# A change to a kernel

A Trainium2 kernel in raw Bass. Each change is traced through the code before it is run; then its result is given, and at the end why.

## The inputs

From the reference program:

~~~python
kernel_name = 'mk_gnn_resnorm_d4_gnn_r8_202e2d'
~~~

The reference program's inputs, by name, type and shape:

~~~text
x: float32 [256, 768]
src: int32 [4096]
dst: int32 [4096]
edge_type_3: int32 [4096]
L0_gnn_query_embs: float32 [8, 64, 768]
L0_gnn_W_rel1: float32 [3, 768, 768]
L0_gnn_W_root1: float32 [768, 768]
L0_gnn_b1: float32 [768]
L0_gnn_W_rel2: float32 [3, 768, 768]
L0_gnn_W_root2: float32 [768, 768]
L0_gnn_b2: float32 [768]
L0_gnn_Wg: float32 [768, 1536]
L0_gnn_bg: float32 [768]
L0_gnn_Wq: float32 [768, 1536]
L0_gnn_bq: float32 [768]
L1_gnn_W1: float32 [768, 768]
L1_gnn_b1: float32 [768]
L1_gnn_W2: float32 [768, 768]
L1_gnn_b2: float32 [768]
L2_gnn_W: float32 [768, 768]
L2_gnn_b: float32 [768]
L3_gnn_W1: float32 [3, 768, 768]
L3_gnn_q1: float32 [768, 4]
L3_gnn_k1: float32 [768, 4]
L3_gnn_b1: float32 [768]
L3_gnn_W2: float32 [3, 768, 768]
L3_gnn_q2: float32 [768, 1]
L3_gnn_k2: float32 [768, 1]
L3_gnn_b2: float32 [768]
~~~

## The kernel

This version passes the check below. Parts that the changes do not touch are left out, as marked.

~~~python
from contextlib import ExitStack
import concourse.bass as bass
from concourse import mybir
P = 128
N = 256
NM = N // P
F = 768
FC = F // P
FH = F // 2
E = 4096
EC = E // P
R = 3
B = 8
NB = N // B
L = 64
LH = 32
NJ = 4
JS = NB // NJ
STEPS = B * JS
HEADS = (4, 1)
BANKS = 8
RAW = 3
RING = FC
HOT = 4
ATT = 4
LAG = 3
CHUNKS = (slice(0, 512), slice(512, 2 * F))
REDS = STEPS + LAG
BIG = 1e30
EPS = 1e-5
EPS_Z = 1e-16
SLOPE = 0.2
ALU = mybir.AluOpType
ACT = mybir.ActivationFunctionType
AX = mybir.AxisListType
# ... lines 36 to 40 left out
WEIGHTS = ["WgT_q"]
GATE_AT = []
# ... lines 43 to 49 left out
BY_POOL = [WEIGHTS.index(_n) for _n in ("WgT_q", "W1_1", "W2_0")]
def plan_tiles():
# ... lines 52 to 77 left out
    for k in range(2):
# ... lines 79 to 82 left out
        if k == 0:
            t += [(("att", m, h), "V") for m in range(NM) for h in range(2)]
            t += [(("hT", c), "S") for c in range(FC)]
        else:
            t += [(("out", 3, m, h), "V") for m in range(NM) for h in range(2)]
    return t
TILES = plan_tiles()
NUMBER = {name: i for i, (name, _) in enumerate(TILES)}
KIND = dict(TILES)
DRAINS = {name: sum((e == "A") == (KIND[name] == "A") for _, e in TILES[:i + 1]) for name, i in NUMBER.items()}
HIGHS = {name: sum(e == "S" for _, e in TILES[:i + 1]) for name, i in NUMBER.items()}
def build(nc, a, out):
    ctx = ExitStack()
    with ctx:
        def sem(name):
            return ctx.enter_context(nc.semaphore(name))
        def sb(name, shape, dt=F32, stack=ctx):
            return stack.enter_context(nc.sbuf_tensor(name, shape, dt))
        raw = sb("weight_raw", [P, RAW, F])
        Wr = sb("weight_split", [P, RING, 2, F], F32R)
        HA = sb("colsA", [P, 2, FC, N], F32R)
        HB = sb("colsB", [P, 2, FC, N], F32R)
        QX = sb("qi_cols", [P, 2, FC, N], F32R)
        TY = sb("y_rows", [P, NM, F])
        Hf = sb("h_cols", [P, FC, N])
        Acnt = sb("edge_counts", [P, NM, R, N])
# ... lines 109 to 114 left out
        qk = [sb(f"qk{k}", [P, FC, 2 * HEADS[k]]) for k in range(2)]
        qks = [sb(f"qk_split{k}", [P, FC, 2, 2 * HEADS[k]], F32R) for k in range(2)]
        fold = [sb(f"fold{k}", [4 * HEADS[k], 2 * HEADS[k]]) for k in range(2)]
        wqk = [sb(f"wqk{k}", [P, 2, FC, R * 2 * HEADS[k]], F32R) for k in range(2)]
        QN = sb("q_of_node", [P, NM, R * 2 * HEADS[0]])
        KT = window[0:R * 2 * HEADS[0], :]
# ... lines 121 to 147 left out
        with ExitStack() as stage:
            sb("moving_stays_1", [P, B, 2, F], F32R, stage)
            Y = sb("products", [P, 2, NM, R, F], F32R, stage)
        with ExitStack() as stage:
            U = sb("edge_scores", [P, NM, HEADS[0], R, N], F32, stage)
            PT = sb("edge_weights_T", [P, NM, HEADS[0], R, N], F32, stage)
# ... lines 154 to 159 left out
        def flat(t):
            return t[:, :, :].rearrange("p c n -> p (c n)")
# ... lines 162 to 173 left out
        ps = ctx.enter_context(nc.psum_tensor("ps", [P, BANKS, 512], F32))
        gsum = [ps[:, 3 * i:3 * i + 3, :].rearrange("p b n -> p (b n)") for i in range(2)]
        gqi = [ps[:, 6 + h, 0:FH] for h in range(2)]
        def psum(name, width, parts=P):
            return ps[0:parts, NUMBER[name] % BANKS, 0:width]
        tile_full = sem("tile_full")
        drained = {"A": sem("drained_by_act"), "V": sem("drained_by_dve")}
        raw_in = [sem(f"raw_in{s}") for s in range(RAW)]
        high_made = sem("high_made")
        low_by_pool = sem("low_by_pool")
        low_by_dve = sem("low_by_dve")
        chunks_used = sem("chunks_used")
        tile_high = sem("tile_high")
        ints_in = sem("ints_in")
# ... lines 188 to 207 left out
        prods_summed = sem("prods_summed")
# ... lines 209 to 218 left out
        AFTER = {"h0": 0, "gate0": FC, "h1": 2 * FC, "gcn": 3 * FC}
        th_ready = sem("th_ready")
        gate_scaled = sem("gate_scaled")
        gate_added = sem("gate_added")
# ... lines 223 to 239 left out
        def wait_drained(eng, *names):
            most = {}
            for name in names:
                e = "A" if KIND[name] == "A" else "V"
                most[e] = max(most.get(e, 0), DRAINS[name])
            for e, n in most.items():
                eng.wait_ge(drained[e], n)
        def wait_split(eng, n):
            i = (n - 1) // FC
            same = sum((k in BY_POOL) == (i in BY_POOL) for k in range(i))
            eng.wait_ge(low_by_pool if i in BY_POOL else low_by_dve, same * FC + (n - 1) % FC + 1)
        def wait_full(eng, name):
            eng.wait_ge(tile_full, NUMBER[name] + 1)
        def place_hg(queue, m):
            for q in range(B // NM):
                b = m * (B // NM) + q
                for part in range(2):
                    rows = hg[q * NB:(q + 1) * NB, part, m, :].bitcast(F32)
                    queue.dma_start(Mt[(2 + part) * LH:(3 + part) * LH, b, :, :].bitcast(F32),
                                    rows.unsqueeze(1).broadcast_to([NB, 2, F])).then_inc(hg_in[b], 16)
        @block.sync
        def _(sp):
            for k, name in enumerate(("dst", "src", "etype")):
                sp.dma_start(idx[:, k, :], a[name].rearrange("(p c) -> p c", p=P)).then_inc(ints_in, 16)
            loaded = [0]
            def load_until(i, chunk=0):
                while loaded[0] < min(i * FC + chunk, len(WEIGHTS) * FC):
                    j = loaded[0]
                    if j >= RAW:
                        wait_split(sp, j - RAW + 1)
                    w = a[WEIGHTS[j // FC]].rearrange("(c p) n -> p c n", p=P)
                    sp.dma_start(raw[:, j % RAW, :], w[:, j % FC, :]).then_inc(raw_in[j % RAW], 16)
                    loaded[0] += 1
            qT_rows = a["qT"].rearrange("(c p) n -> p c n", p=P)
            sp.dma_start(q_raw[:, :, :], qT_rows).then_inc(q_in, 16)
            load_until(0, RAW)
            sp.dma_start(x_raw[:, :, :], a["xT"].rearrange("(c p) n -> p c n", p=P)).then_inc(x_in, 16)
            sp.dma_start(bg_raw[:, :], a["bg"]).then_inc(small_in, 16)
            sp.dma_start(bcol[:, :, :], a["bias_cols"]).then_inc(small_in, 16)
            for k in range(2):
                sp.dma_start(qk[k][:, :, :], a[f"qk{k}"]).then_inc(small_in, 16)
            q_rows = a["q"].rearrange("(b h l) f -> b l h f", h=2, l=LH)
            def place_q(g, b, u):
                for n in range(NJ):
                    sp.dma_start(qrep[n * LH:(n + 1) * LH, u, :, :],
                                 q_rows[bass.ds(b, 1), :, :, :].rearrange("o l h f -> (o l) h f")).then_inc(
                        qrep_in[u], 16)
            for g in range(2):
                load_until(GATE_AT[g] - 1, RAW - 1)
                wait_drained(sp, ("agg", g, FC - 1))
                for u in range(2):
                    place_q(g, u, u)
                load_until(GATE_AT[g], RAW - 1)
                for m in range(NM):
                    wait_drained(sp, ("hg", g, m, 1))
                    place_hg(sp, m)
                load_until(GATE_AT[g], 2 * RAW - 1)
                with sp.Fori(1, B // 2) as i2:
                    for u in range(2):
                        sp.wait_ge(prod_ready, i2 * (4 * JS) + (4 + 2 * (STEPS * g + JS * (u - 1))))
                        place_q(g, i2 * 2 + u, u)
            load_until(GATE_AT[1] + 3, RAW - 1)
            sp.wait_ge(gate_added, FC + 1)
            sp.dma_start(xrows[:, :, :], a["x"].rearrange("(m p) f -> p m f", p=P)).then_inc(x_rows_in, 16)
            for k in range(2):
                sp.dma_start(brow[:, k, :], a[f"brow{k}"].partition_broadcast(P)).then_inc(brow_in, 16)
            load_until(WEIGHTS.index("gcn3"))
            sp.wait_ge(xplus_ready, 1)
            sp.dma_start(brow[:, 0, :], a["brow2"].partition_broadcast(P)).then_inc(brow_in, 16)
            load_until(WEIGHTS.index("W1_0"), RAW)
            sp.wait_ge(xplus_ready, 2)
            sp.dma_start(brow[:, 1, :], a["brow3"].partition_broadcast(P)).then_inc(bias1_in, 16)
            load_until(len(WEIGHTS))
            for m in range(NM):
                sp.wait_ge(x_ready, 2 * (NM * 3 + m + 1))
                sp.dma_start(out[m * P:(m + 1) * P, :], xrows[:, m, :]).then_inc(out_done, 16)
            sp.wait_ge(out_done, 16 * NM)
        @block.gpsimd
        def _(pool):
# ... lines 319 to 332 left out
            for k in range(2):
                c = slice(3 * k, 3 * k + 3)
                pool.tensor_tensor(qT[1][:, c, :], q_raw[:, c, :], qT[0][:, c, :], ALU.subtract).then_inc(q_split, 1)
                pool.wait_ge(q_split, k + 1)
            def split_weight(i):
                for c in range(FC):
                    j = i * FC + c
                    pool.wait_ge(high_made, j + 1)
                    pool.tensor_tensor(Wr[:, c, 1, :], raw[:, j % RAW, :], Wr[:, c, 0, :], ALU.subtract).then_inc(
                        low_by_pool, 1)
                    wait_split(pool, j + 1)
            split_weight(BY_POOL[0])
            pool.wait_ge(bg_high, 1)
            pool.tensor_tensor(bg[:, 1, :], bg_raw[:, :], bg[:, 0, :], ALU.subtract).then_inc(bg_split, 1)
            pool.wait_ge(bg_split, 1)
            pool.wait_ge(x_high, 1)
            pool.tensor_tensor(HB[:, 1, :, :], x_raw[:, :, :], HB[:, 0, :, :], ALU.subtract).then_inc(x_split, 1)
            wait_drained(pool, ("qg", 3, 1))
            wait_full(pool, ("AgT", 1))
# ... lines 352 to 359 left out
            for g in range(2):
# ... lines 361 to 370 left out
                pool.wait_ge(tanh_ready, FC * (g + 1))
                pool.tensor_tensor(thT, thT, Hf[:, :, :], ALU.subtract).then_inc(th_ready, 1)
                for c in range(FC):
                    pool.wait_ge(gate_scaled, FC * g + c + 1)
                    pool.tensor_tensor(alpha[:, c, :], alpha[:, c, :], Hf[:, c, :], ALU.add).then_inc(gate_added, 1)
            for k in range(3):
                pool.wait_ge(x_ready, 2 * NM * (k + 1))
                pool.wait_ge(brow_in, 16 * (2 if k < 2 else 3))
                for m in range(NM):
                    ins = pool.tensor_tensor(xplus[:, m, :], xrows[:, m, :], brow[:, k % 2, :], ALU.add)
# ... lines 381 to 385 left out
        def _(pe):
            weight = [0]
            def product(out, x, y, start, stop):
                pe.matmul(out, x[0], y[0], start=start, stop=False, skip_group_check=True)
                pe.matmul(out, x[0], y[1], start=False, stop=False, skip_group_check=True)
                return pe.matmul(out, x[1], y[0], start=False, stop=stop, skip_group_check=True)
            def parts(t, *at):
                return [t[(slice(None), part) + at] for part in range(2)]
            def acquire(name):
                i = NUMBER[name]
                if i >= BANKS:
                    wait_drained(pe, TILES[i - BANKS][0])
            def stream(name, groups, operands, ready=None, first=True, last=True):
                i = weight[0]
                assert WEIGHTS[i] == name, (WEIGHTS[i], name)
                weight[0] += 1
                for n, group in enumerate(groups):
                    for c in range(FC):
                        if n == 0:
                            if ready is not None:
                                ready(c)
                            wait_split(pe, FC * i + c + 1)
                        for tile, out in group:
                            if c == 0 and first:
                                acquire(tile)
                            x, y = operands(tile, c, [Wr[:, c, 0, :], Wr[:, c, 1, :]])
                            mm = product(out, x, y, first and c == 0, last and c == FC - 1)
                            if last and c == FC - 1:
                                mm.then_inc(tile_full, 1)
                        if n == len(groups) - 1 and not (last and c == FC - 1):
                            mm.then_inc(chunks_used, 1)
                if last:
                    pe.drain().then_inc(chunks_used, 1)
            def rows_product(name, tiles, cols, ready=None, first=True, by_rows=False):
                tiles = [(t, psum(t, FH)) for t in tiles]
                groups = [tiles[:2], tiles[2:]] if by_rows else [tiles]
                stream(name, groups,
                       lambda t, c, w: (cols(c, t[-2]), [p[:, t[-1] * FH:(t[-1] + 1) * FH] for p in w]), ready,
                       first)
            def cols_product(name, tiles, x, ready=None, first=True, last=True, by_tile=False):
                tiles = [(t, psum(t, N)) for t in tiles]
                stream(name, [[t] for t in tiles] if by_tile else [tiles],
                       lambda t, c, w: ([p[:, t[-1] * P:(t[-1] + 1) * P] for p in w], parts(x, c)), ready, first, last)
            def of(t):
                return lambda c, m: parts(t, c, slice(m * P, (m + 1) * P))
            def four(*name):
                return [name + (m, h) for m in range(NM) for h in range(2)]
            def six(*name):
                return [name + (c,) for c in range(FC)]
            def after(what):
                return lambda c: pe.wait_ge(cols_out, AFTER[what] + c + 1)
            def qk_rows(k, r):
                C = 2 * HEADS[k]
                i = weight[0]
                assert WEIGHTS[i] == f"W{k + 1}T_{r}"
                weight[0] += 1
                for c in range(FC):
                    wait_split(pe, FC * i + c + 1)
                    for h in range(2):
                        t, f = ("wq", k, r, h), slice(h * FH, (h + 1) * FH)
                        if c == 0:
                            acquire(t)
                        pe.matmul(psum(t, FH, 2 * C), qks[k][:, c, :, :].rearrange("p a c -> p (a c)"),
                                  Wr[:, c, 0, f], start=(c == 0), stop=False, skip_group_check=True)
                        mm = pe.matmul(psum(t, FH, C), qks[k][:, c, 0, :], Wr[:, c, 1, f],
                                       start=False, stop=(c == FC - 1), skip_group_check=True)
                        if c == FC - 1:
                            mm.then_inc(tile_full, 1)
                    if c < FC - 1:
                        mm.then_inc(chunks_used, 1)
                pe.drain().then_inc(chunks_used, 1)
            def qk_transposes(k):
                C = 2 * HEADS[k]
                acquire(("wqk", k))
                wait_drained(pe, ("wq", k, R - 1, 0), ("wq", k, R - 1, 1))
                for r in range(R):
                    for c in range(FC):
                        o = c * R * C + r * C
                        mm = pe.matmul(psum(("wqk", k), 512)[:, o:o + C], wq_rows[r][0:2 * C, c * P:(c + 1) * P],
                                       fold[k][:, :], start=True, stop=True)
                mm.then_inc(tile_full, 1)
            def graph_transposes():
# ... lines 468 to 482 left out
            def edge_chunk(c, u, first, last):
                pe.wait_ge(hot_ready, c + 1)
                for m in range(NM):
                    for h in range(2):
                        mm = pe.matmul(psum(("A", m, h), FH), hot[u][:, F + m * P:F + (m + 1) * P],
                                       hot[u][:, h * FH:(h + 1) * FH], start=first, stop=last,
                                       skip_group_check=True)
                mm.then_inc(hot_used, 1)
                return mm
# ... lines 492 to 512 left out
            for g in range(2):
# ... lines 514 to 530 left out
                def gate_sum(i, k):
                    if k % JS == 0:
                        pe.wait_ge(hg_placed, i * (B // NM) + (B * g + k // JS + 1))
                    for n in range(3):
                        if n < 2:
                            pe.wait_ge(prod_ready, i * STEPS + (2 * (STEPS * g + k) + 1 + n))
                        mm = pe.matmul(gsum[k % 2][:, n * 512:(n + 1) * 512], sel[:, k % JS, :],
                                       Mt_graph[:, bass.ds(i * (B // NM) + k // JS, 1), n * 512:(n + 1) * 512],
                                       start=True, stop=True)
                        if n != 1:
                            mm.then_inc(sum_ready, 1)
                def gate_reduce(k, added):
                    pe.wait_ge(halves_added, added)
                    z = P - NJ - k * NJ
                    for h in range(2):
                        mm = pe.matmul(gqi[h], window[:, z:z + P], att[:, k % ATT, 0, h * FH:(h + 1) * FH],
                                       start=(k == 0), stop=(k == STEPS // NM - 1), skip_group_check=True)
                    mm.then_inc(prods_summed, 1)
                wait_drained(pe, ("wq", g, R - 1, 0), ("wqk", g))
                pe.wait_ge(sel_made, 4)
# ... lines 551 to 568 left out
                cols_product("WqT_h", six("alpha", g), HA, last=False)
                cols_product("WqT_q", six("alpha", g), QX, lambda c: wait_drained(pe, ("qiT", g, c)), first=False,
                             by_tile=(g == 1))
            for h in range(2):
                pe.wait_ge(gate_added, FC + (h + 1) * (FC // 2))
                for m in range(NM):
                    acquire(("out", 0, m, h))
# ... lines 576 to 579 left out
            def to_cols(tiles, rows, ready):
                for m in range(NM):
                    for t in tiles:
                        c = t[-1]
                        if m == 0:
                            acquire(t)
                        if c % (FC // 2) == 0:
                            ready(m, c // (FC // 2))
                        mm = pe.transpose(psum(t, N)[:, m * P:(m + 1) * P], rows[:, m, c * P:(c + 1) * P], ident[:, :])
                        if m == NM - 1:
                            mm.then_inc(tile_full, 1)
            def x_to_cols(k):
                to_cols(six("xT", k), xrows, lambda m, h: pe.wait_ge(x_ready, 2 * (NM * k + m) + h + 1))
            def x_chunk(k):
                return lambda c: wait_drained(pe, ("xT", k, c))
# ... lines 595 to 625 left out
            for k in range(2):
                H, C = HEADS[k], 2 * HEADS[k]
                x = (HB, HA)[k]
                acquire(("KT", k))
                for c in range(FC):
                    wait_drained(pe, ("hT", c) if k else ("xT", 2, c))
                    mm = product(psum(("KT", k), N, R * C), parts(wqk[k], c), parts(x, c), c == 0, c == FC - 1)
                mm.then_inc(tile_full, 1)
# ... lines 634 to 661 left out
                for m in range(NM):
                    for h in range(2):
                        name = ("att", m, h) if k == 0 else ("out", 3, m, h)
                        acquire(name)
                        D = F // H if k == 0 else FH
                        for e in range(FH // D):
                            head = (2 * h + e) if k == 0 else 0
                            f0 = h * FH + e * D
                            for n in range(R * NM):
# ... lines 671 to 675 left out
                if k == 0:
                    to_cols([("hT", c) for c in range(FC)], yrows,
                            lambda m, h: pe.wait_ge(elu_rows, m + 1) if h == 0 else None)
        @block.scalar
        def _(act):
            def drain_copy(name, dst, src):
                wait_full(act, name)
                act.activation(dst, src, ACT.Copy).then_inc(drained["A"], 1)
            split = [0, 0]
            def split_to(i, chunk=0):
                for j in range(split[0], min(i * FC + chunk, len(WEIGHTS) * FC)):
                    act.wait_ge(raw_in[j % RAW], 16 * (j // RAW + 1))
                    if j >= RING:
                        act.wait_ge(chunks_used, j - RING + 1)
                    act.activation(Wr[:, j % RING, 0, :], raw[:, j % RAW, :], ACT.Copy).then_inc(high_made, 1)
                    split[0] = j + 1
            def split_ahead(chunk=FC - 1):
                split[1] += 1
                split_to(split[1], chunk)
            def warm(function):
                act.activation(scratch[:, :], epsc[:, :], function)
            def split_high(name, dst, src):
                wait_full(act, name)
                act.activation(dst, src, ACT.Copy).then_inc(tile_high, 1)
            def four(*name):
                return [name + (m, h) for m in range(NM) for h in range(2)]
            act.wait_ge(q_in, 16)
            for k in range(2):
                c = slice(3 * k, 3 * k + 3)
                act.activation(qT[0][:, c, :], q_raw[:, c, :], ACT.Copy).then_inc(q_high, 1)
            split_to(1)
            act.wait_ge(small_in, 16 * 4)
            act.activation(bg[:, 0, :], bg_raw[:, :], ACT.Copy).then_inc(bg_high, 1)
            act.wait_ge(x_in, 16)
            act.activation(HB[:, 0, :, :], x_raw[:, :, :], ACT.Copy).then_inc(x_high, 1)
            for m in range(NM):
                drain_copy(("A", m, 0), Acnt[:, m, :, :].rearrange("p r n -> p (r n)")[:, 0:FH], psum(("A", m, 0), FH))
# ... lines 713 to 718 left out
            for g in range(2):
                def drain_qk(r):
                    drain_copy(("wq", g, r, 0), wq_rows[r][0:4 * HEADS[g], 0:FH], psum(("wq", g, r, 0), FH, 4 * HEADS[g]))
                for r in range(R):
                    if r < R - 1:
                        split_ahead()
                        drain_qk(r)
                    if g == 0 and r == 0:
# ... lines 727 to 729 left out
                        act.wait_ge(qg_placed, 16 * 8)
                    split_ahead()
                    for t in four("Y", g, r):
                        split_high(t, Y[:, 0, t[-2], r, t[-1] * FH:(t[-1] + 1) * FH], psum(t, FH))
                if g == 0:
                    act.wait_ge(small_in, 16 * 4)
                split_ahead()
                for c in range(FC):
                    wait_full(act, ("agg", g, c))
                    act.activation(Hf[:, c, :], psum(("agg", g, c), N), ACT.Relu,
                                   bias=bcol[:, g, c:c + 1]).then_inc(drained["A"], 1)
                split_ahead()
                for t in four("hg", g):
                    split_high(t, hg[:, 0, t[-2], t[-1] * FH:(t[-1] + 1) * FH], psum(t, FH))
                split_to(GATE_AT[g], RAW - 1)
                drain_qk(R - 1)
                split_high(("wqk", g), wqk[g][:, 0, :, :].rearrange("p c n -> p (c n)"),
                           psum(("wqk", g), FC * R * 2 * HEADS[g]))
                warm(ACT.Sigmoid)
                def sigmoids(first, end):
                    with act.Fori(first // 2, end // 2) as i:
                        for k in range(2):
                            for n in range(2):
                                act.wait_ge(sum_ready, i * 4 + (2 * STEPS * g + 2 * k + n + 1))
                                v = gsum[k][:, CHUNKS[n]]
                                act.activation(v, v, ACT.Sigmoid).then_inc(sig_ready, 1)
                def drain_qi(m):
                    act.wait_ge(prods_summed, REDS * g + LAG + STEPS // NM * (m + 1))
                    for h in range(2):
                        ins = act.activation(yrows[:, m, h * FH:(h + 1) * FH], gqi[h], ACT.Copy)
                    ins.then_inc(qi_rows, 1)
                half = STEPS // NM + LAG + 1
# ... lines 762 to 764 left out
                drain_qi(1)
                for c in range(FC):
                    wait_full(act, ("qiT", g, c))
                    act.activation(thT[:, c, :], psum(("qiT", g, c), N), ACT.Tanh).then_inc(tanh_ready, 1)
                    split_high(("qiT", g, c), QX[:, 0, c, :], psum(("qiT", g, c), N))
                split_ahead(FC)
                split_ahead()
                split_ahead()
                for c in range(FC):
                    wait_full(act, ("alpha", g, c))
                    act.activation(alpha[:, c, :], psum(("alpha", g, c), N), ACT.Sigmoid,
                                   bias=bcol[:, 2, c:c + 1]).then_inc(drained["A"], 1)
            def layer_norm_std(k):
                warm(ACT.Sqrt)
                for m in range(NM):
                    act.wait_ge(var_ready, NM * k + m + 1)
                    act.activation(mv[:, m, 2:3], mv[:, m, 1:2], ACT.Sqrt, bias=epsc[:, :]).then_inc(std_ready, 1)
            def drain_x(k):
                for c in range(FC):
                    split_high(("xT", k, c), HB[:, 0, c, :], psum(("xT", k, c), N))
            def drain_gcn(k, slot):
                split_ahead()
                for t in four("Yg", k):
                    split_high(t, Yg[:, 0, slot, t[-2], t[-1] * FH:(t[-1] + 1) * FH], psum(t, FH))
            act.wait_ge(const_made, 9)
            layer_norm_std(0)
            drain_x(0)
            drain_gcn(0, 0)
            for c in range(FC):
                wait_full(act, ("agg", 2, c))
# ... lines 795 to 798 left out
            drain_x(1)
            drain_gcn(2, 0)
            layer_norm_std(2)
            drain_x(2)
            for k in range(2):
                H, C = HEADS[k], 2 * HEADS[k]
                drain_copy(("KT", k), KT[0:R * C, :], psum(("KT", k), N, R * C))
                drain_copy(("QN", k), QN[:, :, 0:R * C], psum(("QN", k), NM * R * C).rearrange("p (m c) -> p m c", m=NM))
                wait_drained(act, ("QN", k))
                for i in range((H * R + 1) // 2):
                    wait_full(act, ("Kb", k, i))
                    for e in range(2 * i, min(2 * i + 2, H * R)):
                        h, r = e // R, e % R
                        ins = act.activation(U[:, 0, h, r, :], psum(("Kb", k, i), 512)[:, (e % 2) * N:(e % 2 + 1) * N],
# ... lines 813 to 815 left out
                def exps(m):
                    act.wait_ge(nmax_ready, NM * k + m + 1)
                    for h in range(H):
                        v = U[:, m, h, :, :].rearrange("p r n -> p (r n)")
                        act.activation(v, v, ACT.Exp, bias=smx[:, m, 1, h:h + 1]).then_inc(e_ready, 1)
                for r in range(R):
                    split_ahead()
                    if r == 0:
                        for m in range(NM):
# ... lines 825 to 840 left out
        def _(dve):
            links = [0]
            def link(ins):
                links[0] += 1
                ins.then_inc(dve_chain, 1)
                dve.wait_ge(dve_chain, links[0])
            def drain_copy(name, dst, src):
                wait_full(dve, name)
                dve.tensor_copy(dst, src).then_inc(drained["V"], 1)
            split = [0, 0]
            def split_to(i, chunk=0):
                for j in range(split[0], min(i * FC + chunk, len(WEIGHTS) * FC)):
                    if j // FC not in BY_POOL:
                        dve.wait_ge(high_made, j + 1)
                        dve.tensor_tensor(Wr[:, j % RING, 1, :], raw[:, j % RAW, :], Wr[:, j % RING, 0, :],
                                          ALU.subtract).then_inc(low_by_dve, 1)
                    split[0] = j + 1
            def split_ahead(chunk=FC - 1):
                split[1] += 1
                split_to(split[1], chunk)
            def split_low(name, dst, src, high):
                dve.wait_ge(tile_high, HIGHS[name])
                dve.tensor_tensor(dst, src, high, ALU.subtract).then_inc(drained["V"], 1)
            def four(*name):
                return [name + (m, h) for m in range(NM) for h in range(2)]
            def half(t):
                return slice(t[-1] * FH, (t[-1] + 1) * FH)
            def split_cols(t, c, src):
                link(dve.tensor_copy(t[:, 0, c, :], src))
                dve.tensor_tensor(t[:, 1, c, :], src, t[:, 0, c, :], ALU.subtract).then_inc(cols_out, 1)
            def split_relu(g):
                for c in range(FC):
                    wait_drained(dve, ("agg", g, c))
                    split_cols(HA, c, Hf[:, c, :])
# ... lines 875 to 881 left out
            def one_hots(c, u, wait):
                if wait:
                    dve.wait_ge(hot_used, c - (HOT - 1))
                dve.tensor_scalar(hot[u][:, 0:F], iota_h[:, :], comb[:, bass.ds(c, 1)], None, ALU.is_equal)
                dve.tensor_scalar(hot[u][:, F:F + N], iota_h[:, 0:N], idxf[:, 0, bass.ds(c, 1)], None,
                                  ALU.is_equal).then_inc(hot_ready, 1)
# ... lines 888 to 925 left out
            for k in range(2):
                C = 2 * HEADS[k]
                link(dve.tensor_copy(qks[k][:, :, 0, :], qk[k][:, :, :]))
                dve.tensor_tensor(qks[k][:, :, 1, :], qk[k][:, :, :], qks[k][:, :, 0, :], ALU.subtract).then_inc(
                    qk_split, 1)
                dve.tensor_tensor(fold[k][:, :], ident[0:2 * C, 0:C], ident[0:2 * C, C:2 * C], ALU.add).then_inc(
# ... lines 932 to 937 left out
            for g in range(2):
                def drain_qk(r):
                    drain_copy(("wq", g, r, 1), wq_rows[r][0:4 * HEADS[g], FH:F], psum(("wq", g, r, 1), FH, 4 * HEADS[g]))
                for r in range(R):
                    if r < R - 1:
                        if (g, r) != (1, 0):
                            split_ahead()
                        drain_qk(r)
                    if g == 0 and r == 0:
# ... lines 947 to 949 left out
                        for s in range(NM):
# ... lines 951 to 953 left out
                            dve.scalar_tensor_tensor(out=AgT[:, 1, s, :], in0=v, scalar=cnt[:, s, 7:8], in1=AgT[:, 0, s, :],
                                                     op0=ALU.mult, op1=ALU.subtract).then_inc(drained["V"], 1)
                    split_ahead()
                    for t in four("Y", g, r):
                        split_low(t, Y[:, 1, t[-2], r, half(t)], psum(t, FH), Y[:, 0, t[-2], r, half(t)])
                split_ahead()
                split_relu(g)
                split_ahead()
                for t in four("hg", g):
                    split_low(t, hg[:, 1, t[-2], half(t)], psum(t, FH), hg[:, 0, t[-2], half(t)])
                split_to(GATE_AT[g], RAW - 1)
                drain_qk(R - 1)
                v = [wqk[g][:, part, :, :].rearrange("p c n -> p (c n)") for part in range(2)]
                split_low(("wqk", g), v[1], psum(("wqk", g), FC * R * 2 * HEADS[g]), v[0])
                with dve.Fori(0, B // 2) as i2:
                    for k in range(2 * JS):
                        u = k // JS
                        if k % JS == 0:
                            dve.wait_ge(qrep_in[u], i2 * (16 * NJ) + 16 * NJ * (B // 2 * g + 1))
                        dve.wait_ge(prods_summed, i2 * (2 * JS) + (REDS * g + k))
                        for n in range(2):
                            dve.wait_ge(sig_ready, i2 * (4 * JS) + (2 * (STEPS * g + k) + n + 1))
                            dve.tensor_tensor(att_flat[k % ATT][:, CHUNKS[n]], gsum[k % 2][:, CHUNKS[n]],
                                              qrep_flat[u][:, CHUNKS[n]], ALU.mult).then_inc(prod_ready, 1)
                for c in range(FC):
                    split_low(("qiT", g, c), QX[:, 1, c, :], psum(("qiT", g, c), N), QX[:, 0, c, :])
                split_ahead(FC)
                split_ahead()
                split_ahead()
                dve.wait_ge(th_ready, g + 1)
                for c in range(FC):
                    wait_drained(dve, ("alpha", g, c))
                    dve.tensor_tensor(alpha[:, c, :], alpha[:, c, :], thT[:, c, :], ALU.mult).then_inc(gate_scaled, 1)
                if g == 0:
                    for c in range(FC):
                        dve.wait_ge(gate_added, c + 1)
                        split_cols(HB, c, alpha[:, c, :])
                        split_to(split[1] + 1, min(c + 1, FC - 1))
                    split[1] += 1
            def normalise(k, tiles, add):
                def statistics(t):
                    m, h = t[-2:]
                    wait_drained(dve, t)
                    ins = dve.bn_stats(stat[:, m, h, :], y_half(m, h))
                    if h == 1:
                        link(ins)
                        dve.bn_aggr(mv[:, m, 0:2], stat[:, m, :, :]).then_inc(var_ready, 1)
                for n, t in enumerate(tiles):
                    m, h = t[-2:]
                    wait_full(dve, t)
                    add(m, h, psum(t, FH)).then_inc(drained["V"], 1)
                    if n > 0:
                        statistics(tiles[n - 1])
                statistics(tiles[-1])
                for m in range(NM):
                    dve.wait_ge(std_ready, NM * k + m + 1)
                    link(dve.reciprocal(mv[:, m, 3:4], mv[:, m, 2:3]))
                    for h in range(2):
                        f = slice(h * FH, (h + 1) * FH)
                        dve.tensor_scalar(xrows[:, m, f], yrows[:, m, f], mv[:, m, 0:1], mv[:, m, 3:4], ALU.subtract,
                                          ALU.mult).then_inc(x_ready, 1)
            def y_half(m, h):
                return yrows[:, m, h * FH:(h + 1) * FH]
            def drain_x(k):
                for c in range(FC):
                    split_low(("xT", k, c), HB[:, 1, c, :], psum(("xT", k, c), N), HB[:, 0, c, :])
            def drain_gcn(k, slot):
                split_ahead()
                for t in four("Yg", k):
                    split_low(t, Yg[:, 1, slot, t[-2], half(t)], psum(t, FH), Yg[:, 0, slot, t[-2], half(t)])
            def residual(k):
                x = xrows if k == 0 else xplus
                normalise(k, [t for t, _ in TILES if t[:2] == ("out", k)], lambda m, h, tile: dve.tensor_tensor(
                    y_half(m, h), tile, x[:, m, h * FH:(h + 1) * FH], ALU.add))
            dve.wait_ge(x_rows_in, 16)
            residual(0)
# ... lines 1030 to 1037 left out
            drain_gcn(2, 0)
            dve.wait_ge(xplus_ready, 2)
            residual(2)
            drain_x(2)
            for k in range(2):
                H, C = HEADS[k], 2 * HEADS[k]
                split_ahead()
                wait_drained(dve, ("QN", k))
                kb = (H * R + 1) // 2
                for i in range(kb):
                    dve.wait_ge(u_ready, k * ((HEADS[0] * R + 1) // 2) + i + 1)
                    for e in range(2 * i, min(2 * i + 2, H * R)):
                        h, r = e // R, e % R
                        ins = dve.tensor_scalar(U[:, 1, h, r, :], psum(("Kb", k, i), 512)[:, (e % 2) * N:(e % 2 + 1) * N],
                                                QN[:, 1, r * C + h:r * C + h + 1], None, ALU.add)
                    ins.then_inc(drained["V"], 1)
                wait_drained(dve, ("Kb", k, kb - 1))
                for m in range(NM):
                    v = U[:, m, 0:H, :, :].rearrange("p h r n -> p (h r n)")
                    link(dve.scalar_tensor_tensor(out=v, in0=v, scalar=SLOPE, in1=v, op0=ALU.mult, op1=ALU.max))
                    for h in range(H):
                        v = U[:, m, h, :, :].rearrange("p r n -> p (r n)")
                        ins = dve.tensor_tensor_reduce(v, v, hide[:, m, :, :].rearrange("p r n -> p (r n)"), 1.0,
                                                       -3e38, ALU.add, ALU.max, smx[:, m, 0, h:h + 1])
# ... lines 1062 to 1073 left out
                for _ in range(2):
                    split_ahead()
                for m in range(NM):
                    for h in range(H):
                        drain_copy(("PT", k, m, h, 1), PT[:, 1, h, :, m * P:(m + 1) * P],
                                   psum(("PT", k, m, h, 1), FH).rearrange("p (r n) -> p r n", r=R))
                if k == 0:
                    D = F // H
                    dve.wait_ge(bias1_in, 16)
                    for m in range(NM):
# ... lines 1084 to 1094 left out
                        t = yrows[:, m, :]
                        dve.tensor_scalar(elu_m[:, m, :], t, 0.0, None, ALU.min).then_inc(elu_min, 1)
                        link(dve.tensor_scalar(t, t, 0.0, -1.0, ALU.max, ALU.add))
                        dve.wait_ge(elu_exp, m + 1)
# ... lines 1099 to 1106 left out
def kernel(**inputs):
# ... lines 1108 to 1111 left out
    def cols(w):
        return np.ascontiguousarray(np.transpose(w))
    def chunks(v):
        return np.ascontiguousarray(np.swapaxes(v.reshape(FC, P, -1), 0, 1))
# ... lines 1116 to 1137 left out
    a = {k: nc.dram_tensor(f"in_{k}", x.shape, mb.dt.from_np(x.dtype), kind="ExternalInput").ap()
         for k, x in arrays.items()}
    out = nc.dram_tensor("out_x", (N, F), mb.dt.float32, kind="ExternalOutput").ap()
# ... lines 1141 to 1144 left out
~~~

## The check

Each version is built for the chip and then run in the instruction-level simulator with its race detector on. The run must end, and the outputs must be finite and agree with the reference within bounds. A version can fail by a data race, a semaphore race, a deadlock, NaN or inf, wrong values, a read of memory that it has not written, or a refusal by the build. The simulator fills memory that was never written with NaN and refuses most reads of bytes that still belong to an earlier tile.

## Change 1, to the kernel above

~~~diff
--- before.py
+++ after.py
@@ -19,8 +19,7 @@
 STEPS = B * JS
 HEADS = (4, 1)
 BANKS = 8
-RAW = 3
-RING = FC
+RING = 7
 HOT = 4
 ATT = 4
 LAG = 3
@@ -98,8 +97,10 @@
             return ctx.enter_context(nc.semaphore(name))
         def sb(name, shape, dt=F32, stack=ctx):
             return stack.enter_context(nc.sbuf_tensor(name, shape, dt))
-        raw = sb("weight_raw", [P, RAW, F])
-        Wr = sb("weight_split", [P, RING, 2, F], F32R)
+        Wh = sb("weight_high", [P, RING, F], F32R)
+        with ExitStack() as stage:
+            raw = sb("weight_raw", [P, RING, F], F32, stage)
+        Wl = sb("weight_low", [P, RING, F], F32R)
         HA = sb("colsA", [P, 2, FC, N], F32R)
         HB = sb("colsB", [P, 2, FC, N], F32R)
         QX = sb("qi_cols", [P, 2, FC, N], F32R)
@@ -178,7 +179,7 @@
             return ps[0:parts, NUMBER[name] % BANKS, 0:width]
         tile_full = sem("tile_full")
         drained = {"A": sem("drained_by_act"), "V": sem("drained_by_dve")}
-        raw_in = [sem(f"raw_in{s}") for s in range(RAW)]
+        raw_in = [sem(f"raw_in{s}") for s in range(RING)]
         high_made = sem("high_made")
         low_by_pool = sem("low_by_pool")
         low_by_dve = sem("low_by_dve")
@@ -265,14 +266,14 @@
             def load_until(i, chunk=0):
                 while loaded[0] < min(i * FC + chunk, len(WEIGHTS) * FC):
                     j = loaded[0]
-                    if j >= RAW:
-                        wait_split(sp, j - RAW + 1)
+                    if j >= RING:
+                        sp.wait_ge(chunks_used, j - RING + 1)
                     w = a[WEIGHTS[j // FC]].rearrange("(c p) n -> p c n", p=P)
-                    sp.dma_start(raw[:, j % RAW, :], w[:, j % FC, :]).then_inc(raw_in[j % RAW], 16)
+                    sp.dma_start(raw[:, j % RING, :], w[:, j % FC, :]).then_inc(raw_in[j % RING], 16)
                     loaded[0] += 1
             qT_rows = a["qT"].rearrange("(c p) n -> p c n", p=P)
             sp.dma_start(q_raw[:, :, :], qT_rows).then_inc(q_in, 16)
-            load_until(0, RAW)
+            load_until(1, 1)
             sp.dma_start(x_raw[:, :, :], a["xT"].rearrange("(c p) n -> p c n", p=P)).then_inc(x_in, 16)
             sp.dma_start(bg_raw[:, :], a["bg"]).then_inc(small_in, 16)
             sp.dma_start(bcol[:, :, :], a["bias_cols"]).then_inc(small_in, 16)
@@ -285,28 +286,27 @@
                                  q_rows[bass.ds(b, 1), :, :, :].rearrange("o l h f -> (o l) h f")).then_inc(
                         qrep_in[u], 16)
             for g in range(2):
-                load_until(GATE_AT[g] - 1, RAW - 1)
+                load_until(GATE_AT[g] - 1, 1)
                 wait_drained(sp, ("agg", g, FC - 1))
                 for u in range(2):
                     place_q(g, u, u)
-                load_until(GATE_AT[g], RAW - 1)
+                load_until(GATE_AT[g], 1)
                 for m in range(NM):
                     wait_drained(sp, ("hg", g, m, 1))
                     place_hg(sp, m)
-                load_until(GATE_AT[g], 2 * RAW - 1)
+                load_until(GATE_AT[g] + 1, 1)
                 with sp.Fori(1, B // 2) as i2:
                     for u in range(2):
                         sp.wait_ge(prod_ready, i2 * (4 * JS) + (4 + 2 * (STEPS * g + JS * (u - 1))))
                         place_q(g, i2 * 2 + u, u)
-            load_until(GATE_AT[1] + 3, RAW - 1)
-            sp.wait_ge(gate_added, FC + 1)
+            sp.wait_ge(prods_summed, 2 * REDS)
             sp.dma_start(xrows[:, :, :], a["x"].rearrange("(m p) f -> p m f", p=P)).then_inc(x_rows_in, 16)
             for k in range(2):
                 sp.dma_start(brow[:, k, :], a[f"brow{k}"].partition_broadcast(P)).then_inc(brow_in, 16)
             load_until(WEIGHTS.index("gcn3"))
             sp.wait_ge(xplus_ready, 1)
             sp.dma_start(brow[:, 0, :], a["brow2"].partition_broadcast(P)).then_inc(brow_in, 16)
-            load_until(WEIGHTS.index("W1_0"), RAW)
+            load_until(WEIGHTS.index("W1_0"), 1)
             sp.wait_ge(xplus_ready, 2)
             sp.dma_start(brow[:, 1, :], a["brow3"].partition_broadcast(P)).then_inc(bias1_in, 16)
             load_until(len(WEIGHTS))
@@ -338,7 +338,8 @@
                 for c in range(FC):
                     j = i * FC + c
                     pool.wait_ge(high_made, j + 1)
-                    pool.tensor_tensor(Wr[:, c, 1, :], raw[:, j % RAW, :], Wr[:, c, 0, :], ALU.subtract).then_inc(
+                    s = j % RING
+                    pool.tensor_tensor(Wl[:, s, :], raw[:, s, :], Wh[:, s, :], ALU.subtract).then_inc(
                         low_by_pool, 1)
                     wait_split(pool, j + 1)
             split_weight(BY_POOL[0])
@@ -408,7 +409,7 @@
                         for tile, out in group:
                             if c == 0 and first:
                                 acquire(tile)
-                            x, y = operands(tile, c, [Wr[:, c, 0, :], Wr[:, c, 1, :]])
+                            x, y = operands(tile, c, [t[:, (FC * i + c) % RING, :] for t in (Wh, Wl)])
                             mm = product(out, x, y, first and c == 0, last and c == FC - 1)
                             if last and c == FC - 1:
                                 mm.then_inc(tile_full, 1)
@@ -446,8 +447,8 @@
                         if c == 0:
                             acquire(t)
                         pe.matmul(psum(t, FH, 2 * C), qks[k][:, c, :, :].rearrange("p a c -> p (a c)"),
-                                  Wr[:, c, 0, f], start=(c == 0), stop=False, skip_group_check=True)
-                        mm = pe.matmul(psum(t, FH, C), qks[k][:, c, 0, :], Wr[:, c, 1, f],
+                                  Wh[:, (FC * i + c) % RING, f], start=(c == 0), stop=False, skip_group_check=True)
+                        mm = pe.matmul(psum(t, FH, C), qks[k][:, c, 0, :], Wl[:, (FC * i + c) % RING, f],
                                        start=False, stop=(c == FC - 1), skip_group_check=True)
                         if c == FC - 1:
                             mm.then_inc(tile_full, 1)
@@ -684,12 +685,10 @@
             split = [0, 0]
             def split_to(i, chunk=0):
                 for j in range(split[0], min(i * FC + chunk, len(WEIGHTS) * FC)):
-                    act.wait_ge(raw_in[j % RAW], 16 * (j // RAW + 1))
-                    if j >= RING:
-                        act.wait_ge(chunks_used, j - RING + 1)
-                    act.activation(Wr[:, j % RING, 0, :], raw[:, j % RAW, :], ACT.Copy).then_inc(high_made, 1)
+                    act.wait_ge(raw_in[j % RING], 16 * (j // RING + 1))
+                    act.activation(Wh[:, j % RING, :], raw[:, j % RING, :], ACT.Copy).then_inc(high_made, 1)
                     split[0] = j + 1
-            def split_ahead(chunk=FC - 1):
+            def split_ahead(chunk=FC - 2):
                 split[1] += 1
                 split_to(split[1], chunk)
             def warm(function):
@@ -741,7 +740,6 @@
                 split_ahead()
                 for t in four("hg", g):
                     split_high(t, hg[:, 0, t[-2], t[-1] * FH:(t[-1] + 1) * FH], psum(t, FH))
-                split_to(GATE_AT[g], RAW - 1)
                 drain_qk(R - 1)
                 split_high(("wqk", g), wqk[g][:, 0, :, :].rearrange("p c n -> p (c n)"),
                            psum(("wqk", g), FC * R * 2 * HEADS[g]))
@@ -768,12 +766,15 @@
                     act.activation(thT[:, c, :], psum(("qiT", g, c), N), ACT.Tanh).then_inc(tanh_ready, 1)
                     split_high(("qiT", g, c), QX[:, 0, c, :], psum(("qiT", g, c), N))
                 split_ahead(FC)
-                split_ahead()
-                split_ahead()
+                split_ahead(FC)
+                if g == 0:
+                    split_ahead()
                 for c in range(FC):
                     wait_full(act, ("alpha", g, c))
                     act.activation(alpha[:, c, :], psum(("alpha", g, c), N), ACT.Sigmoid,
                                    bias=bcol[:, 2, c:c + 1]).then_inc(drained["A"], 1)
+                if g == 1:
+                    split_ahead()
             def layer_norm_std(k):
                 warm(ACT.Sqrt)
                 for m in range(NM):
@@ -783,8 +784,10 @@
                 for c in range(FC):
                     split_high(("xT", k, c), HB[:, 0, c, :], psum(("xT", k, c), N))
             def drain_gcn(k, slot):
-                split_ahead()
+                split_to(split[1] + 1)
                 for t in four("Yg", k):
+                    if t[-2:] == (1, 0):
+                        split_ahead(3)
                     split_high(t, Yg[:, 0, slot, t[-2], t[-1] * FH:(t[-1] + 1) * FH], psum(t, FH))
             act.wait_ge(const_made, 9)
             layer_norm_std(0)
@@ -802,6 +805,7 @@
             drain_x(2)
             for k in range(2):
                 H, C = HEADS[k], 2 * HEADS[k]
+                split_to(split[1] + 1)
                 drain_copy(("KT", k), KT[0:R * C, :], psum(("KT", k), N, R * C))
                 drain_copy(("QN", k), QN[:, :, 0:R * C], psum(("QN", k), NM * R * C).rearrange("p (m c) -> p m c", m=NM))
                 wait_drained(act, ("QN", k))
@@ -852,10 +856,10 @@
                 for j in range(split[0], min(i * FC + chunk, len(WEIGHTS) * FC)):
                     if j // FC not in BY_POOL:
                         dve.wait_ge(high_made, j + 1)
-                        dve.tensor_tensor(Wr[:, j % RING, 1, :], raw[:, j % RAW, :], Wr[:, j % RING, 0, :],
-                                          ALU.subtract).then_inc(low_by_dve, 1)
+                        s = j % RING
+                        dve.tensor_tensor(Wl[:, s, :], raw[:, s, :], Wh[:, s, :], ALU.subtract).then_inc(low_by_dve, 1)
                     split[0] = j + 1
-            def split_ahead(chunk=FC - 1):
+            def split_ahead(chunk=FC - 2):
                 split[1] += 1
                 split_to(split[1], chunk)
             def split_low(name, dst, src, high):
@@ -961,7 +965,6 @@
                 split_ahead()
                 for t in four("hg", g):
                     split_low(t, hg[:, 1, t[-2], half(t)], psum(t, FH), hg[:, 0, t[-2], half(t)])
-                split_to(GATE_AT[g], RAW - 1)
                 drain_qk(R - 1)
                 v = [wqk[g][:, part, :, :].rearrange("p c n -> p (c n)") for part in range(2)]
                 split_low(("wqk", g), v[1], psum(("wqk", g), FC * R * 2 * HEADS[g]), v[0])
@@ -978,8 +981,9 @@
                 for c in range(FC):
                     split_low(("qiT", g, c), QX[:, 1, c, :], psum(("qiT", g, c), N), QX[:, 0, c, :])
                 split_ahead(FC)
-                split_ahead()
-                split_ahead()
+                split_ahead(FC)
+                if g == 0:
+                    split_ahead()
                 dve.wait_ge(th_ready, g + 1)
                 for c in range(FC):
                     wait_drained(dve, ("alpha", g, c))
@@ -988,8 +992,10 @@
                     for c in range(FC):
                         dve.wait_ge(gate_added, c + 1)
                         split_cols(HB, c, alpha[:, c, :])
-                        split_to(split[1] + 1, min(c + 1, FC - 1))
+                        split_to(split[1] + 1, min(c + 1, FC - 2))
                     split[1] += 1
+                else:
+                    split_ahead()
             def normalise(k, tiles, add):
                 def statistics(t):
                     m, h = t[-2:]
@@ -1018,8 +1024,10 @@
                 for c in range(FC):
                     split_low(("xT", k, c), HB[:, 1, c, :], psum(("xT", k, c), N), HB[:, 0, c, :])
             def drain_gcn(k, slot):
-                split_ahead()
+                split_to(split[1] + 1)
                 for t in four("Yg", k):
+                    if t[-2:] == (1, 0):
+                        split_ahead(3)
                     split_low(t, Yg[:, 1, slot, t[-2], half(t)], psum(t, FH), Yg[:, 0, slot, t[-2], half(t)])
             def residual(k):
                 x = xrows if k == 0 else xplus
@@ -1041,7 +1049,7 @@
             drain_x(2)
             for k in range(2):
                 H, C = HEADS[k], 2 * HEADS[k]
-                split_ahead()
+                split_to(split[1] + 1)
                 wait_drained(dve, ("QN", k))
                 kb = (H * R + 1) // 2
                 for i in range(kb):
@@ -1052,6 +1060,7 @@
                                                 QN[:, 1, r * C + h:r * C + h + 1], None, ALU.add)
                     ins.then_inc(drained["V"], 1)
                 wait_drained(dve, ("Kb", k, kb - 1))
+                split_ahead()
                 for m in range(NM):
                     v = U[:, m, 0:H, :, :].rearrange("p h r n -> p (h r n)")
                     link(dve.scalar_tensor_tensor(out=v, in0=v, scalar=SLOPE, in1=v, op0=ALU.mult, op1=ALU.max))
~~~

### Trace

1. The diff, in order.
 - Constants: RAW goes away and RING becomes 7.
 - Buffers: Wr becomes `Wh` and `Wl`. `raw` is taken from a closed `stage` stack just before `Wl`, so the two share bytes.
 - `raw_in` has seven semaphores.
 - sync: loads wait on `chunks_used`, and the `load_until` arguments change. The wait before `xrows` becomes `prods_summed`.
 - pool, pe: slots are indexed by j % 7.
 - scalar and vector: the `split_ahead` default drops from FC-1 to FC-2. `split_to(GATE_AT[g], RAW - 1)` is removed. Splits after the gate, in drain_gcn and in the attention layers are moved.

2. Space and aliasing. The old bytes per partition were 3·3072 + 6·2·3072 = 46080. The new ones are 7·3072 for `Wh` and 7·3072 for `raw`/`Wl`, 43008 in all, so the total shrinks. Both aliased tensors are 21504 bytes, and slot s coincides exactly. Does `Wl[:, s, :]` destroy `raw` too early? Its writer waits `high_made >= j + 1`, so ACT has read the slot. The subtract itself reads and writes the same address element by element, with no shifted overlap. VectorE and GpSimd may both write SBUF. This closes.

3. Reuse of a slot. Load j=7 waits `chunks_used >= 1`, so PE has finished chunk 0 in both `Wh[0]` and `Wl[0]`. Load j=20 waits for 14, which covers chunk 13 in slot 6. ACT overwrites `Wh` only after `raw_in[j % RING]` reaches 16·(j//7+1), and that DMA was issued behind the same wait. Two DMAs on one `raw_in` never overlap, because chunk j cannot be used before its load has landed. The Trainium skill, on why a DMA increments its semaphore by 16, asks for one semaphore per in-flight slot, and that holds here. No race is found.

4. PE indices. In `stream` the slot is (FC·i+c) % 7, and in `qk_rows` it is the same expression with i taken before `weight[0] += 1`. Pool uses s = j % RING with j = i·FC+c. All agree. `chunks_used` gains six per weight: five or six on matmuls, plus the drain when `last`.

5. Which weight is split before the gate? Write G for GATE_AT[g]. The WEIGHTS list is only partly printed, but a bound follows from the passing code. There sync runs `load_until(GATE_AT[g] - 1, RAW - 1)`, loading j < 6(G-1)+2, and then `wait_drained(sp, ("agg", g, FC - 1))`. ACT increments that drain only after the `split_ahead()` placed before the agg loop, which needs every j < 6s+5, s being split[1] there. The passing code ends, so 6s+5 <= 6G-4, giving s <= G-2. The next `split_ahead()`, before hg, makes split[1] <= G-1.

6. The same point in the new version. `split_ahead` defaults to FC-2 = 4, so after the one before hg, ACT's split[0] is at most 6(G-1)+4 = 6G-2. Chunks 6G-2 and 6G-1, the last two of weight G-1, have no high part. The old `split_to(GATE_AT[g], RAW - 1)` ran to 6G+2, past both. That line is deleted on both ACT and DVE. The next printed ACT split is `split_ahead(FC)`, after `drain_qi(1)`.

7. Who needs those two chunks before `split_ahead(FC)`? First candidate: `drain_qk(R - 1)` comes next on ACT and waits `wait_full` of ("wq", g, 2, 0). After the gate the alpha products use WqT_h and WqT_q. The new `split_ahead(FC)` pair fills weights G and G+1, which fits those two names and leaves weight G-1 as W{g+1}T_2. In `qk_rows`, PE runs `wait_split(pe, FC * i + c + 1)` at c=4. That needs a low part of chunk 6G-2, which needs its high part. ACT would stand at `wait_full` and never make it. The list order is inferred here, so the point needs a check that does not use it.

8. A check without the order. Sync now runs `load_until(GATE_AT[g] + 1, 1)` before its Fori, so it loads j up to 6G+6. The load of j = 6G+6 waits `chunks_used >= 6G+6-7+1 = 6G`, so PE must have used all of weight G-1, chunk 6G-1 included. PE needs `wait_split` for that chunk. If it is not one of Pool's, DVE would make the low part after `high_made >= 6G`; if Pool makes it, Pool waits for the same count. ACT's count stays at 6G-2 at most until after the gate.

9. Can ACT pass the gate while sync stands there? Sync has placed only b=0 and b=1 with the two `place_q(g, u, u)` calls. For the trip i2=1, DVE waits `qrep_in[u] >= 64 + 64·(4g+1)`, which is 128 at g=0, while `qrep_in[0]` holds 64. The other `place_q` calls are in sync's Fori, behind the blocked load. DVE then gives no `prod_ready` for b=2, PE cannot finish the sums and reductions, and ACT cannot satisfy `drain_qi(1)`. That wait is REDS·0 + LAG + 2·(STEPS//NM) of `prods_summed`. The cycle is sync on PE, PE on ACT's split, and ACT on the gate that sync feeds. Lines 762-764 are left out and sit between the half computation and `drain_qi(1)`. A split there would still come after the blocked `drain_qk(R - 1)` of step 7.

10. Does DVE offer a way out? It also loses its `split_to(GATE_AT[g], RAW - 1)`, and its printed `split_ahead(FC)` stands after its Fori over the gate. Even if DVE came early it would stop at `high_made`. No other printed line increments `high_made`.

11. Remaining places. drain_gcn now begins with `split_to(split[1] + 1)`, which finishes the current weight before its drains, then `split_ahead(3)` midway. The attention layers start the same way. For g=1 the third split follows the alpha drains, with both gate weights already filled by FC. Nothing fails there before the gate at g=0. `prods_summed >= 2 * REDS` = 2·(STEPS+LAG) is exactly the number of `gate_reduce` increments implied by REDS over both gates, so moving the `xrows` load behind it introduces no unreachable count.

12. Weighing. The aliasing of `raw` and `Wl`, the riskiest new access, is closed by `high_made` and `chunks_used`. The missing completion of weight G-1 holds on every schedule. It is met at the first gate, before any output is written, so the forecast is a hang.

Verdict before the run: it deadlocks (chance of passing: 5 in 100).

### Result

The version deadlocked.

~~~text
DeadlockException: Deadlock detected!
simulate(): machine quiescent with 28 timeline(s) still parked — deadlock:
  core 0 I-1713: parked on SemWait { wait: SyncWait { sync_type: semaphore, id: 112, ant_name: Some("low_by_dve"), wait_mode: sem_ge_imm, wait_value: Some(47), wait_reg: None }, receive_overhead_ns: 29 }
  core 0 I-200: parked on SemWait { wait: SyncWait { sync_type: semaphore, id: 113, ant_name: Some("chunks_used"), wait_mode: sem_ge_imm, wait_value: Some(53), wait_reg: None }, receive_overhead_ns: 0 }
  core 0 I-5524: parked on SemWait { wait: SyncWait { sync_type: semaphore, id: 100, ant_name: Some("tile_full"), wait_mode: sem_ge_imm, wait_value: Some(47), wait_reg: None }, receive_overhead_ns: 8 }
[cut]
~~~

## Trying a fix

Steps 6 to 8 found it. `low_by_dve` 47 is chunk 52's low part, which PE awaits; `chunks_used` 53 is sync's load of chunk 59. With G = 9, splitting stops at 6G-2 = 52. Both engines must finish weight G-1 before `drain_qk(R - 1)`, in both gates.

~~~diff
--- before.py
+++ after.py
@@ -741,4 +741,5 @@
                 for t in four("hg", g):
                     split_high(t, hg[:, 0, t[-2], t[-1] * FH:(t[-1] + 1) * FH], psum(t, FH))
+                split_to(GATE_AT[g])
                 drain_qk(R - 1)
                 split_high(("wqk", g), wqk[g][:, 0, :, :].rearrange("p c n -> p (c n)"),
@@ -966,4 +967,5 @@
                 for t in four("hg", g):
                     split_low(t, hg[:, 1, t[-2], half(t)], psum(t, FH), hg[:, 0, t[-2], half(t)])
+                split_to(GATE_AT[g])
                 drain_qk(R - 1)
                 v = [wqk[g][:, part, :, :].rearrange("p c n -> p (c n)") for part in range(2)]
~~~

Chunks 52 and 53 now get each part before the engine that makes it waits for the last `wq` tiles. Their loads need only `chunks_used` 46 and 47, so PE completes weight 8, sync gets past its load of chunk 60 and feeds the gate. No buffer grows, and `split[1]` is unchanged. The remaining risk is the later part that the hang hid: the `xrows` load behind `prods_summed`, and splits in left-out lines. A pass is likely. Chance of passing: 83 in 100.

The patched version passed the check.

The run confirms that finishing weight G-1 before `drain_qk(R - 1)` cures the deadlock; the patched version was not run on a chip. G = 9 is inferred, as is the single Pool weight counted before chunk 52. No run tested either hunk, or either gate, alone. Part of the deleted split returns, without its two chunks of the next weight, so both engines again put those splits before the last `wq` drain. The shared bytes, seven slots and moved splits stay.

## Why change 1 failed

The deciding rule comes from the code: a wait ends only if its increments can be issued. Here the increments for a weight's last chunks stood, in each splitting engine's program order, behind a drain that needs the whole weight. The passing kernel was protected by the deleted `split_to(GATE_AT[g], RAW - 1)`, which ran past those chunks before that drain. A chip would hang too, as these are real semaphore waits with no possible increment (not run there).

The trace in hindsight. Steps 6 and 7 decided it. Step 9 is false in closing the cycle with "ACT on the gate that sync feeds": ACT blocks earlier, at `drain_qk(R - 1)`, as step 7 had said. Sync's blocked load is a consequence; it parks at j = 59, one load before the 6G+6 of step 8. Step 7's weight order was inferred; the result supports it. Step 11's "exactly the number of `gate_reduce` increments" was a guess, since the loop that calls it is left out; the patched version keeps that wait and ends.

To carry over. When a prefetch depth is cut or a catch-up split is deleted, count for each weight the last chunk made before the next wait on a tile that needs the whole weight, on each engine that makes a part.
